# A change to a kernel

A Trainium2 kernel in raw Bass. Each change is traced through the code before it is run; then its result is given, and at the end why.

## The inputs

From the reference program:

~~~python
kernel_name = 'mk_conv_preact_d4_conv_nchw128_c5f77c'
~~~

The reference program's inputs, by name, type and shape:

~~~text
x: float32 [8, 128, 56, 56]
L0_conv_W_qkv: float32 [128, 384]
L0_conv_b_qkv: float32 [384]
L0_conv_lepe_w: float32 [128, 1, 3, 3]
L0_conv_lepe_b: float32 [128]
L0_conv_W_o: float32 [128, 128]
L0_conv_b_o: float32 [128]
L1_conv_gamma: float32 [128]
L1_conv_beta: float32 [128]
L1_conv_w_in: float32 [256, 128]
L1_conv_b_in: float32 [256]
L1_conv_w_ih: float32 [512, 256]
L1_conv_b_ih: float32 [512]
L1_conv_w_hh: float32 [512, 512]
L1_conv_b_hh: float32 [512]
L1_conv_w_out: float32 [128, 512]
L1_conv_b_out: float32 [128]
L2_conv_w3: float32 [128, 128, 3, 3]
L2_conv_w1: float32 [128, 128]
L2_conv_b: float32 [128, 128]
L3_conv_w1: float32 [128, 128, 3, 3]
L3_conv_w2: float32 [128, 128, 3, 3]
L3_conv_gamma1: float32 [128]
L3_conv_beta1: float32 [128]
L3_conv_mean1: float32 [128]
L3_conv_var1: float32 [128]
L3_conv_gamma2: float32 [128]
L3_conv_beta2: float32 [128]
L3_conv_mean2: float32 [128]
L3_conv_var2: float32 [128]
~~~

## The kernel

This version passes the check below. Parts that the changes do not touch are left out, as marked.

~~~python
import concourse.bass as bass
from concourse import mybir
from contextlib import ExitStack
F32 = mybir.dt.float32
F32R = mybir.dt.float32r
U32 = mybir.dt.uint32
ACT = mybir.ActivationFunctionType
ALU = mybir.AluOpType
AXX = mybir.AxisListType.X
B, C, H, W = 8, 128, 56, 56
HW = H * W
ROWS = 8
BLK = ROWS * W
NBLK = H // ROWS
GROUP = 4
GN_EPS = 1e-5
NWIN = 7
WIN = H // NWIN
P2 = NWIN * NWIN
W2 = WIN * WIN
HEADS = 8
HD = C // HEADS
TOPK = 4
# ... lines 24 to 29 stand in the diff
L = HW // SEG
WARM = 56
COLS = B * SEG
# ... lines 33 to 41 left out
def rsqrt_vector(e, r, v, tmp, done, d0):
# ... lines 43 to 45 left out
    e.tensor_tensor(tmp, v, r, ALU.mult).then_inc(done, 1)
# ... lines 47 to 53 left out
def rnn(nc, mk, a, X, bank, A, Bb, gn_tensor, gn_vector, gn_scalar, x1_dram, g_dram, s_gd, s_mvw, passed):
    CH = 2 * COLS
    with ExitStack() as ctx:
        sb, _, sem = mk(ctx)
# ... lines 58 to 69 left out
        pin = [sb(f"w_in_{k}", [C, RIN], F32R) for k in ("hi", "lo")]
        pih = [sb(f"w_ih_{k}", [128, NI, RH], F32R) for k in ("hi", "lo")]
        pout = [sb(f"w_out_{k}", [128, NH, C], F32R) for k in ("hi", "lo")]
        xa = sb("xa", [C, 2, COLS])
        xp = [sb(f"xa_{k}", [C, 2, 2, COLS], F32R) for k in ("hi", "lo")]
        tz = sb("tz", [128, 2, NI, CH])
        inp = sb("inp", [128, NI, CH])
        ip = [sb(f"inp_{k}", [128, 2, NI, CH], F32R) for k in ("hi", "lo")]
        h = sb("h", [128, 4, NH, COLS])
        hp = [sb(f"h_{k}", [128, 4, NH, COLS], F32R) for k in ("hi", "lo")]
# ... lines 80 to 107 left out
        def pre_product(pe, I, q):
# ... lines 109 to 111 left out
            for i in range(NI):
                ins = split_product(pe, bank[4 + q][:, i * CH:(i + 1) * CH], [w[:, i * 128:(i + 1) * 128] for w in pin],
                                    x, True, True)
            ins.then_inc(s_pre, 1)
        def y_product(pe, Y, q):
            pe.wait_ge(s_yd, Y + 1)
            pe.wait_ge(s_sp, Y * 2 + 6)
            for k in range(NH):
                ins = split_product(pe, bank[6 + q][:, 0:CH], [w[:, k, :] for w in pout],
                                    [v[:, 2 * q:2 * q + 2, k, :] for v in hp], k == 0, k == NH - 1)
            ins.then_inc(s_y, 1)
        def gates(pe, P, I, q, save):
            pe.wait_ge(s_inp, I + 3)
            for m in range(NH):
                pe.wait_ge(s_h, P * 8 + m + 1)
                for i in range(NI):
                    ins = split_product(pe, bank[m][:, 0:CH], [w[:, i, m * 128:(m + 1) * 128] for w in pih],
# ... lines 129 to 131 left out
        def step(pe, P, q, tt, prev, saved=None, restored=None, started=None):
            for m in range(NH):
# ... lines 134 to 137 left out
                for k in range(NH):
# ... lines 139 to 142 left out
                    ins = pe.matmul(bank[m][:, tt * COLS:(tt + 1) * COLS], w_hh[:, k, m * 128:(m + 1) * 128],
# ... lines 144 to 540 left out
BORDERS = 4
def zero_border(e, pad, done):
    for edge in (0, H + 1):
        e.memset(pad[:, :, edge, :].bitcast(F32), 0.0).then_inc(done, 1)
    for edge in (0, W + 1):
        e.memset(pad[:, :, 1:1 + H, edge:edge + 1].bitcast(F32), 0.0).then_inc(done, 1)
RB = 14
NRB = H // RB
TW = W // 2
PART = RB * W
PROD = RB * TW
# ... lines 552 to 556 left out
def split_points(dve, raw, tmp, u_hi, u_lo, done, d0):
    w = raw.rearrange("p (y x) c -> p y x c", y=3)
    even, both = tmp[:, 0:384].rearrange("p (y c) -> p y c", y=3), tmp[:, 384:1152].rearrange("p (y e c) -> p y e c", y=3, e=2)
    hi, lo = (u[:].rearrange("p (y s) c -> p y s c", y=3) for u in (u_hi, u_lo))
# ... lines 561 to 573 left out
def masked_conv(nc, mk, a, X, bank, A, Bb, gn_tensor, gn_vector, gn_scalar, s_gd, s_bst, s_mvw, image_stats, passed):
    NQ = NRB * B
    with ExitStack() as ctx:
        sb, _, sem = mk(ctx)
# ... lines 578 to 597 left out
        with nc.Block() as block:
# ... lines 599 to 604 left out
            def _(pool):
                def lo(q):
# ... lines 607 to 625 left out
            def _(act):
# ... lines 627 to 634 left out
                def hi(q):
# ... lines 636 to 662 left out
            def _(dve):
# ... lines 664 to 702 left out
                def part_stats(q):
                    n, b = divmod(q, NRB)
                    dve.wait_ge(s_x, q + 1)
                    for h in range(2):
                        ins = dve.bn_stats(stats[:, 2 * b + h, :], X[:, q * PART + h * PROD:q * PART + (h + 1) * PROD])
# ... lines 708 to 726 left out
            def _(pe):
                gn_tensor(pe, 1)
                pe.wait_ge(s_u, SPLIT_STEPS)
                for q in range(NQ):
# ... lines 731 to 734 left out
                    for j in ORDER:
                        for dy in range(3):
                            k = dy * 4 + SLOT[j]
                            at = slice(dy * TW, dy * TW + PROD)
                            ins = split_product(pe, bank[4 * (q % 2) + j][:, 0:PROD], (u_hi[:, k, :], u_lo[:, k, :]),
                                                (v[:, q % 3, 0, SLOT[j], at], v[:, q % 3, 1, SLOT[j], at]), dy == 0, dy == 2)
                        ins.then_inc(s_m, 1)
def conv_pair(nc, mk, a, X, bank, A, Bb, gn_tensor, gn_vector, gn_scalar, xblk, passed, s_gd, out):
    NQ = 2 * NRB * B
    with ExitStack() as ctx:
        sb, _, sem = mk(ctx)
# ... lines 746 to 750 left out
        u = [[sb(f"u{i}_{k}", [C, 12, C], F32R) for k in ("hi", "lo")] for i in (1, 2)]
# ... lines 752 to 776 left out
        with nc.Block() as block:
# ... lines 778 to 790 left out
            def _(pool):
# ... lines 792 to 796 left out
                def lo(q):
# ... lines 798 to 809 left out
            def _(act):
# ... lines 811 to 820 left out
                def hi(q):
# ... lines 822 to 931 left out
            def _(pe):
                gn_tensor(pe, 2)
                pe.wait_ge(s_u, SPLIT_STEPS)
                for q in range(NQ):
# ... lines 936 to 942 left out
                    for j in ORDER:
                        for dy in range(3):
                            k = dy * 4 + SLOT[j]
                            at = slice(dy * TW, dy * TW + PROD)
                            ins = split_product(pe, bank[4 * (q % 2) + j][:, 0:PROD], (u[i][0][:, k, :], u[i][1][:, k, :]),
                                                (v[:, q % 3, 0, SLOT[j], at], v[:, q % 3, 1, SLOT[j], at]), dy == 0, dy == 2)
                        ins.then_inc(s_m, 1)
def program(nc, a, out, last_stage=4):
    root = ExitStack()
    with root:
        def mk(ctx):
            def sb(n, s, d=F32):
                return ctx.enter_context(nc.sbuf_tensor(n, s, d))
            def ps(n, s, d=F32):
                return ctx.enter_context(nc.psum_tensor(n, s, d))
            def sem(n):
                return ctx.enter_context(nc.semaphore(n))
            return sb, ps, sem
        sb, psm, sem = mk(root)
        x_in = a["x"].rearrange("n c h w -> n c (h w)")
        x1_dram = nc.dram_tensor("x1_backup", [B, C, HW], F32, kind="Internal").ap()
        g_dram = nc.dram_tensor("first_gates", [PW, 128, NH * 2 * COLS], F32, kind="Internal").ap()
        v_dram = nc.dram_tensor("v_windows", [B * P2, W2, C], F32, kind="Internal").ap()
        s_root = sem("groupnorm_root")
        s_passed = sem("waits_passed")
        s_w4 = sem("group_matrix_loaded")
        X = sb("X", [C, B * HW + L])
        bank = [psm(f"bank{i}", [128, 512]) for i in range(8)]
# ... lines 971 to 983 left out
        def passed(e):
            e.sem_inc(s_passed, 1)
# ... lines 986 to 1011 left out
        def image_stats(e, n, done, stats=bn):
# ... lines 1013 to 1016 left out
            e.tensor_copy(mv[:, bass.ds(n, 1), :], mv1[:].unsqueeze(1)).then_inc(s_mvw, 1)
        def xblk(n, b):
            return X[:, bass.ds(n * HW + b * BLK, BLK)]
        with ExitStack() as c0:
# ... lines 1021 to 1026 left out
            im, iv, ir, it = (inorm[:, i:i + 1] for i in range(2, 6))
            s_w = sem("weights_loaded")
            s_padz = sem("pads_zero")
# ... lines 1030 to 1036 stand in the diff
            s_lg = sem("logits_product")
            s_tk = sem("topk_steps")
            s_row = sem("routes_ready")
            s_kg, s_vg = sem("keys_gathered"), [sem(f"values_gathered{i}") for i in range(3)]
            s_S = sem("scores_product")
            s_mx, s_ex, s_rd = sem("score_max"), sem("exp_done"), sem("sum_reciprocal")
            s_nP, s_nF = sem("probs_normalised"), sem("first_probs_normalised")
# ... lines 1044 to 1056 stand in the diff
            eoq, bq = sb("eo_scaled", [C, 2]), sb("bq_even_odd", [C, 2])
            b64 = sb("bias_sums", [C, 2])
            xsum = sb("window_sum", [C, P2])
            ident = sb("ident", [C, C])
# ... lines 1061 to 1067 stand in the diff
            lg = sb("lg", [P2, P2])
            m8 = sb("m8", [P2, 8])
            ix = sb("ix", [P2, 8], U32)
# ... lines 1071 to 1075 left out
            xb = PT[:, 0, 0:2 * BLK].rearrange("p (s k) -> p s k", s=2)
            nmx = sb("nmx", [C, 2, PAIRS])
# ... lines 1078 to 1098 stand in the diff
                    skip_runtime_bounds_check_because="positions among P2 values")[1]
            def input_stats(dve, m, b):
                dve.bn_stats(bni[:, b, :], xblk(m, b)).then_inc(s_ib, 1)
            def input_aggregate(dve, m):
                dve.wait_ge(s_ib, m * NBLK + NBLK)
                passed(dve)
# ... lines 1105 to 1108 left out
            def input_mean(dve, m):
# ... lines 1110 to 1113 left out
                dve.tensor_tensor(it, mi[:, 0:1], im, ALU.subtract).then_inc(s_id, 1)
                dve.wait_ge(s_id, d0 + 2)
                dve.scalar_tensor_tensor(iv, it, it, mi[:, 1:2], ALU.mult, ALU.add).then_inc(s_id, 1)
# ... lines 1117 to 1125 left out
            def input_scale(dve, m):
                d0 = m * IN_DVE
                dve.wait_ge(s_ir, m + 1)
                rsqrt_vector(dve, ir, iv, it, s_id, d0 + 4)
                dve.scalar_tensor_tensor(it, im, -1.0, ir, ALU.mult, ALU.mult).then_inc(s_id, 1)
# ... lines 1131 to 1136 stand in the diff
                e.dma_start(vg[64 * (r % 2):64 * (r % 2) + 64, slot, r // 2, :],
                            v_dram[bass.ds(source, 1)].rearrange("u k c -> (u k) c")).then_inc(s_vg[slot], 16)
            with nc.Block() as block:
                @block.sync
                def _(sp):
# ... lines 1142 to 1147 stand in the diff
                                     (vec[:, 5:6], a["b_q"])):
# ... lines 1149 to 1156 stand in the diff
                                         vst[:, b % 2, 0:3, :]).then_inc(s_vst[b % 2], 16)
                            sp.dma_start(v_dram[bass.ds(n * P2 + b * NWIN + 6, 1)].rearrange("u k c -> (u k) c"),
                                         vst[0:64, b % 2, 3, :]).then_inc(s_vst[b % 2], 16)
                        sp.wait_ge(s_tk, n * 3 + 4)
                        passed(sp)
                        sp.wait_ge(s_kg, (n * P2) + 1)
                        passed(sp)
                        sp.wait_ge(s_Tc, (n * P2) * 2 + 1)
                        passed(sp)
                        sp.dma_start(row[0:1, :], ix[:, 0:TOPK]).then_inc(s_row, 16)
                        sp.wait_ge(s_vst[0], n * (STORED * 4) + STORED * 4 + 16)
                        passed(sp)
                        sp.wait_ge(s_vst[1], n * (STORED * 3) + STORED * 3 + 16)
                        passed(sp)
                        sp.wait_ge(s_row, n * 16 + 32)
                        passed(sp)
                        sp.wait_ge(s_O, n * P2 + 3)
                        passed(sp)
                        def gather(w, slot):
                            idx = routes(sp, w)
                            sp.wait_ge(s_O, n * P2 + w + 1)
# ... lines 1178 to 1187 stand in the diff
                                     X[:, bass.ds(n * HW, HW)]).then_inc(s_bak, 16)
# ... lines 1189 to 1197 stand in the diff
                    pool.sem_inc(s_pV, 2)
# ... lines 1199 to 1205 stand in the diff
                        pool.wait_ge(s_k, n * NBLK + NBLK)
                        passed(pool)
                        def window(w, par):
                            pool.wait_ge(s_S, (n * P2 + w) * PAIRS)
                            passed(pool)
                            for r, i in enumerate(routes(pool, w)):
                                ins = pool.tensor_copy(kg[:, par, r * W2:(r + 1) * W2], kT[:, bass.ds(i * W2, W2)])
                            ins.then_inc(s_kg, 1)
                        def norm_first(w, par):
# ... lines 1215 to 1232 left out
                    pool.wait_ge(s_S, (B * P2 + 1) * PAIRS)
                @block.scalar
                def _(act):
                    def evac_act(act, n, b):
                        par = b % 2
                        act.wait_ge(s_pq, n * NBLK + b + 1)
                        act.wait_ge(s_S, n * P2 * PAIRS + PAIRS)
                        for i in range(2):
                            ins = act.activation(qT[:, b * NWIN:(b + 1) * NWIN, i * W2:(i + 1) * W2],
                                                 bank[4 * par][:, 0:BLK].rearrange("p (w k) -> p w k", k=W2), ACT.Identity,
                                                 bias=bq[:, i:i + 1], scale=eoq[:, i:i + 1])
                        ins.then_inc(s_q, 1)
                        act.wait_ge(s_pV, n * NBLK + b + 3)
                        act.wait_ge(s_vst[par], n * (STORED * (4 - par)) + STORED * (b // 2) + 16)
                        act.activation(vst[:, par, 0:3, :], bank[4 * par + 3][:, 0:384].rearrange("p (i c) -> p i c", c=C),
# ... lines 1248 to 1254 stand in the diff
                        act.wait_ge(s_O, n * P2 + 3)
                        for b in range(NBLK):
# ... lines 1257 to 1259 left out
                            xw = xblk(n, b).rearrange("p (r w c) -> p w r c", r=ROWS, c=WIN)
                            act.activation(xb[:, b % 2, :].rearrange("p (w r c) -> p w r c", r=ROWS, c=WIN), xw,
                                           ACT.Identity, bias=Bb[:, bass.ds(n, 1)], scale=A[:, bass.ds(n, 1)])\
                                .then_inc(s_xb, 1)
# ... lines 1264 to 1266 left out
                        def exps(w, par):
                            if not isinstance(w, int):
                                act.wait_ge(s_T, n * P2 + w)
                            for j in range(PAIRS):
                                act.wait_ge(s_mx, (n * P2 + w) * PAIRS + j + 2)
                                act.activation(Pr[:, par, j, :], bank[j][:, 0:KEYS], ACT.Exp,
                                               bias=nmx[:, par, j:j + 1], accum_out=den[:, par, j:j + 1])\
                                    .then_inc(s_ex, 1)
                        def turned(w, par):
                            act.wait_ge(s_T, n * P2 + w + 2)
                            act.wait_ge(s_O, n * P2 + w + 2)
                            for i in range(2):
                                act.activation(PT[:, par, i * 512:(i + 1) * 512], bank[4 + i][:], ACT.Copy)\
                                    .then_inc(s_Tc, 1)
# ... lines 1281 to 1286 stand in the diff
                        passed(act)
                        act.wait_ge(s_row, n * 16 + 32)
                        passed(act)
                        fourth(0, 0)
                        act.wait_ge(s_T, n * P2 + 1)
                        exps(0, 0)
                        with act.Fori(0, (P2 - 1) // 6) as k:
# ... lines 1294 to 1301 left out
                def _(dve):
                    dve.wait_ge(s_ldx[0], 16)
                    for b in range(NBLK):
                        input_stats(dve, 0, b)
                    input_aggregate(dve, 0)
# ... lines 1307 to 1328 stand in the diff
                            dve.wait_ge(s_xb, n * NBLK + b + 2)
                            dve.tensor_reduce(xsum[:, b * NWIN:(b + 1) * NWIN], xb[:, par, :]
                                              .rearrange("p (w k) -> p w k", k=W2), AXX, ALU.add).then_inc(s_qs, 1)
                            dve.wait_ge(s_pk, n * NBLK + b + 1)
                            if b == 0:
                                dve.wait_ge(s_kg, n * P2 + 1)
# ... lines 1335 to 1346 stand in the diff
                                .then_inc(s_ws, 1)
                        dve.wait_ge(s_lg, n + 1)
                        dve.tensor_scalar(lg[:], bank[1][0:P2, 0:P2], QSCALE / (W2 * W2), None, ALU.mult).then_inc(s_tk, 1)
                        dve.wait_ge(s_tk, n * 3 + 2)
                        passed(dve)
                        dve.max(m8[:], lg[:]).then_inc(s_tk, 1)
                        dve.wait_ge(s_tk, n * 3 + 3)
                        dve.wait_ge(s_row, n * 16 + 16)
                        passed(dve)
                        dve.max_index(ix[:], m8[:], lg[:]).then_inc(s_tk, 1)
                        def maxes(w, par):
                            for j in range(PAIRS):
                                dve.wait_ge(s_S, (n * P2 + w + 1) * PAIRS + j + 1)
                                dve.tensor_reduce(nmx[:, par, j:j + 1], bank[j][:, 0:KEYS], AXX, ALU.max, negate=True)\
# ... lines 1361 to 1376 stand in the diff
                            return dve.bn_stats(bn[:, b, :], xblk(n, b))
                        def second(w):
                            dve.wait_ge(s_om, n * P2 + w + 1)
                            at = slice(w % NWIN * W2, (w % NWIN + 1) * W2)
                            dve.scalar_tensor_tensor(oT[:, w // NWIN % 2, at], bank[6][:, W2:2 * W2], eo[:, 1:2],
                                                     oh[:], ALU.mult, ALU.add).then_inc(s_o, 1)
# ... lines 1383 to 1396 stand in the diff
                                out_stats(b)
                            if more and w in STATS_AT:
# ... lines 1399 to 1403 left out
                            if more and w == MEAN_AT:
# ... lines 1405 to 1407 left out
                        for w in range(P2):
                            par = w % 2
                            maxes(w, par)
                            dve.wait_ge(s_ex, (n * P2 + w) * PAIRS + 3)
                            dve.reciprocal(rden[:, par, 0:2], den[:, par, 0:2]).then_inc(s_rd, 1)
# ... lines 1413 to 1416 left out
                            dve.tensor_scalar(Pr[:, par, 3, :], Pr[:, par, 3, :], rden[:, par, 3:4], None, ALU.mult)\
                                .then_inc(s_nP, 1)
# ... lines 1419 to 1426 left out
                    with dve.Fori(0, B - 1) as n:
                        image(n, True)
                    image(B - 1, False)
                @block.tensor
                def _(pe):
# ... lines 1432 to 1441 stand in the diff
                                pe.wait_ge(s_ex, n * P2 * PAIRS + 1)
                            if b == 1:
                                pe.wait_ge(s_Tc, n * P2 * 2 + 1)
                                pe.wait_ge(s_o, n * P2 + 1)
                                pe.wait_ge(s_ev, n * NBLK + 1)
                            par = b % 2
                            xs = xb[:, par, :]
                            bq, bk, bv, bV = bank[4 * par:4 * par + 4]
                            pe.wait_ge(s_xb, n * NBLK + b + 2)
                            if b >= 2:
                                pe.wait_ge(s_q, n * NBLK + b - 1)
                                pe.wait_ge(s_k, n * NBLK + b - 1)
                                pe.wait_ge(s_v, n * NBLK + b - 1)
                                pe.wait_ge(s_V, n * NBLK + b)
                            pe.matmul(bq[:, 0:BLK], w_qkv[:, 0:C], xs, start=True, stop=True).then_inc(s_pq, 1)
                            pe.matmul(bk[:, 0:BLK], w_qkv[:, C:2 * C], xs, start=True, stop=True).then_inc(s_pk, 1)
# ... lines 1458 to 1460 left out
                            for i in range(4):
                                m = 128 if i < 3 else 64
                                ins = pe.matmul(bV[0:m, i * C:(i + 1) * C], xs[:, i * 128:i * 128 + m],
                                                w_qkv[:, 2 * C:3 * C], start=True, stop=True)
                            ins.then_inc(s_pV, 1)
                        pe.wait_ge(s_qs, (n + 1) * NBLK)
                        pe.wait_ge(s_q, n * NBLK + NBLK)
                        for i in range(2):
                            pe.matmul(bank[0][:, i * P2:(i + 1) * P2], w_qkv[:, i * C:(i + 1) * C], xsum[:],
# ... lines 1470 to 1496 stand in the diff
                            for j in range(PAIRS):
                                if not (isinstance(w, int) and w == 0):
                                    pe.wait_ge(s_ex, (n * P2 + w - 1) * PAIRS + j + 2)
                                pe.matmul(bank[j][:, 0:KEYS], qT[32 * j:32 * j + 32, w, :], kg[32 * j:32 * j + 32, par, :],
                                          start=True, stop=True).then_inc(s_S, 1)
                        def turn(w, par):
                            pe.wait_ge(s_nF, (n * P2 + w) * 2 + 1)
                            pe.wait_ge(s_Tc, (n * P2 + w) * 2 + 1)
                            for j in range(PAIRS):
                                if j == 2:
                                    pe.wait_ge(s_nF, (n * P2 + w) * 2 + 2)
                                if j == 3:
                                    pe.wait_ge(s_nP, n * P2 + w + 2)
                                for c in range(2):
                                    ins = pe.transpose(bank[4 + j // 2][:, (j % 2 * 2 + c) * C:(j % 2 * 2 + c + 1) * C],
                                                       Pr[:, par, j, c * C:(c + 1) * C], ident[:])
                            ins.then_inc(s_T, 1)
                        def attend(w, par, slot, third):
# ... lines 1515 to 1520 stand in the diff
                                                    vg[:, slot, c, 32 * j:32 * j + 32],
                                                    PT[:, par, (2 * j + c) * C:(2 * j + c + 1) * C],
                                                    start=(c == 0), stop=(c == 1))
                            ins.then_inc(s_O, 1)
                        scores(0, 0)
                        scores(1, 1)
                        turn(0, 0)
                        def fill(w):
# ... lines 1529 to 1540 stand in the diff
                            if more and w in (MEAN_AT, VAR_AT):
                                pe.wait_ge(s_ev, n * NBLK + b + 2)
                                if w == MEAN_AT:
# ... lines 1544 to 1572 left out
def kernel(**inputs):
# ... lines 1574 to 1576 left out
    def cols(v, n):
        return v.reshape(n, 128).T
    i = {k: np.asarray(v) for k, v in inputs.items()}
    ch = np.arange(128)
    one = np.float32(1)
    laid = {
        "x": i["x"],
# ... lines 1584 to 1590 stand in the diff
        "gamma": i["L1_conv_gamma"].reshape(128, 1),
        "beta": i["L1_conv_beta"].reshape(128, 1),
        "w_in": i["L1_conv_w_in"].T,
        "b_in": cols(i["L1_conv_b_in"], 2),
        "w_ih": i["L1_conv_w_ih"].T.reshape(2, 128, 512).transpose(1, 0, 2),
        "b_ih": cols(i["L1_conv_b_ih"], 4),
        "w_hh": i["L1_conv_w_hh"].T.reshape(4, 128, 512).transpose(1, 0, 2),
        "b_hh": cols(i["L1_conv_b_hh"], 4),
        "w_out": i["L1_conv_w_out"].T.reshape(4, 128, 128).transpose(1, 0, 2),
        "b_out": i["L1_conv_b_out"].reshape(128, 1),
        "w3": i["L2_conv_w3"].transpose(1, 2, 3, 0).reshape(128, 9, 128),
        "w1": i["L2_conv_w1"].T,
        "b2": i["L2_conv_b"],
        "c1": i["L3_conv_w1"].transpose(1, 2, 3, 0).reshape(128, 9, 128),
        "c2": i["L3_conv_w2"].transpose(1, 2, 3, 0).reshape(128, 9, 128),
        "g1": i["L3_conv_gamma1"].reshape(128, 1), "h1": i["L3_conv_beta1"].reshape(128, 1),
        "m1": i["L3_conv_mean1"].reshape(128, 1), "v1": i["L3_conv_var1"].reshape(128, 1),
# ... lines 1608 to 1613 stand in the diff
        "off_grid": ((ch[:, None] - ch[None, :]) % 4 != 0).astype(np.float32),
        "ones": np.full((128, 1), one),
# ... lines 1616 to 1618 left out
    for k, v in laid.items():
        v = np.ascontiguousarray(v)
        arrays[f"in_{k}"] = v
        aps[k] = nc.dram_tensor(f"in_{k}", v.shape, F32, kind="ExternalInput").ap()
# ... lines 1623 to 1626 left out
~~~

## The check

Each version is built for the chip and then run in the instruction-level simulator with its race detector on. The run must end, and the outputs must be finite and agree with the reference within bounds. A version can fail by a data race, a semaphore race, a deadlock, NaN or inf, wrong values, a read of memory that it has not written, or a refusal by the build. The simulator fills memory that was never written with NaN and refuses most reads of bytes that still belong to an earlier tile.

## Change 1, to the kernel above

~~~diff
--- before.py
+++ after.py
@@ -24,6 +24,9 @@
 KEYS = TOPK * W2
 PAIRS = HEADS // 2
 QSCALE = float(C) ** -0.5
+STRIP = 32
+STRIPS = C // STRIP
+STACK = 3 * STRIP
 RIN, RH = 256, 512
 NI, NH = RIN // 128, RH // 128
 SEG = 16
@@ -1030,7 +1033,7 @@
             s_xb = sem("xb_ready")
             s_pq, s_pk, s_pv, s_pV = sem("q_product"), sem("k_product"), sem("v_product"), sem("vtok_product")
             s_q, s_k, s_v, s_V = sem("q_ready"), sem("k_ready"), sem("v_ready"), sem("vtok_ready")
-            s_vh = sem("v_hi_ready")
+            s_rep = [sem(f"v_rows_stacked{i}") for i in range(2)]
             s_vst = [sem("v_stored_even"), sem("v_stored_odd")]
             s_qs, s_bq = sem("window_sums"), sem("query_bias_ready")
             s_wp, s_ws = sem("window_sums_product"), sem("window_sums_ready")
@@ -1044,13 +1047,14 @@
             s_T, s_Tc = sem("probs_turned"), sem("turned_copied")
             s_O, s_o, s_om = sem("attended_product"), sem("attended_ready"), sem("attended_half")
             s_out, s_ev = sem("out_product"), sem("out_added")
-            s_lp, s_la = sem("last_lepe_product"), sem("last_lepe_added")
+            s_lp, s_le = sem("lepe_product"), sem("lepe_copied")
             s_cst, s_cp = sem("consts_ready"), sem("consts_product")
             s_bak = sem("x1_saved")
             w_qkv = sb("w_qkv", [C, 3 * C])
             w_o = sb("w_o", [C, C])
-            lw = sb("lw", [C, 9])
-            w_tap = [sb(f"w_tap_{k}", [C, 9, C], F32R) for k in ("hi", "lo")]
+            lw = sb("lw", [STACK, 3 * STRIPS])
+            eye = sb("eye", [STACK, STRIP])
+            w_tap = sb("w_tap", [STACK, 3 * STRIPS, STRIP])
             vec = sb("vec", [C, 6])
             cb = sb("cb", [C, 2])
             eo = sb("eo", [C, 2])
@@ -1061,7 +1065,9 @@
             qT = sb("qT", [C, P2, 2 * W2])
             kT = sb("kT", [C, HW])
             oT = sb("oT", [C, 2, BLK])
-            vpad = [sb(f"vpad_{k}", [C, H + 2, W + 2], F32R) for k in ("hi", "lo")]
+            vpad = sb("vpad", [C, H + 2, W + 2])
+            vrow = sb("v_rows", [STACK, 2, STRIPS, ROWS, W + 2])
+            lp = sb("lepe", [C, 2, BLK])
             vst = sb("vst", [C, 2, 4, C])
             qs = sb("qs", [C, P2])
             ks = sb("ks", [C, P2])
@@ -1078,21 +1084,14 @@
             den = sb("den", [C, 2, PAIRS])
             rden = sb("rden", [C, 2, PAIRS])
             oh = sb("oh", [C, W2])
-            NW = 9
+            NW = 10
             STORED = 32
-            OUT_LAG, ADD_LAG = 2, 3
+            OUT_LAG, ADD_LAG = 3, 4
             STATS_AT = {13: 0, 15: 1, 20: 2, 22: 3, 27: 4, 29: 5, 30: 6}
-            MEAN_AT, VAR_AT = 32, 39
-            def lepe_steps():
-                at = {}
-                for b in range(NBLK - 1):
-                    last = (b + 1) * NWIN + OUT_LAG
-                    steps = range(3, last) if b == 0 else range(b * NWIN + ADD_LAG + 1, last)
-                    steps = [w for w in steps if w not in (MEAN_AT, VAR_AT)]
-                    for i, w in enumerate(steps):
-                        at[w] = (b, 27 * i // len(steps), 27 * (i + 1) // len(steps))
-                return at
-            LEPE_AT = lepe_steps()
+            MEAN_AT, VAR_AT = 33, 40
+            LEPE_AT = {NWIN * (b - 2) + 6 + dx: (b, dx) for b in range(2, NBLK) for dx in range(3)}
+            COPY_AT = {NWIN * (b - 2) + 9: b for b in range(2, NBLK)}
+            STACK_AT = {3: 2, 8: 3, 12: 4, 18: 5, 25: 6}
             def routes(e, w):
                 return nc.values_load_multi_w_load_instructions(
                     row[0:1, bass.ds(w * TOPK, TOPK)], engines=[e.engine], min_val=0, max_val=P2 - 1,
@@ -1131,6 +1130,8 @@
                 dve.tensor_copy(A[:, bass.ds(m, 1)], ir).then_inc(s_id, 1)
                 dve.wait_ge(s_id, d0 + 11)
                 dve.tensor_copy(Bb[:, bass.ds(m, 1)], it).then_inc(s_id, 1)
+            def by_row(t):
+                return t.rearrange("p (w r c) -> p r w c", r=ROWS, c=WIN)
             def following(n):
                 return nc.s_assert_within(n + 1, 1, B - 1, skip_runtime_bounds_check_because="n < B - 1 here")
             def fetch(e, source, r, slot):
@@ -1142,6 +1143,7 @@
                     sp.dma_start(group4[:], a["group4"]).then_inc(s_w4, 16)
                     sp.dma_start(X[:, 0:HW], x_in[0]).then_inc(s_ldx[0], 16)
                     for dst, src in ((w_qkv[:], a["w_qkv"]), (w_o[:], a["w_o"]), (lw[:], a["lepe_w"]),
+                                     (eye[:], a["eye"]),
                                      (vec[:, 0:3], a["b_qkv"]), (vec[:, 3:4], a["lepe_b"]), (vec[:, 4:5], a["b_o"]),
                                      (eo[:], a["even_odd"]),
                                      (ident[:], a["ident"]),
@@ -1149,8 +1151,19 @@
                         sp.dma_start(dst, src, allow_slow_non_contiguous=True).then_inc(s_w, 16)
                     for n in range(1, B):
                         sp.dma_start(X[:, n * HW:(n + 1) * HW], x_in[n]).then_inc(s_ldx[1], 16)
+                    def stack(n, b, dy):
+                        sp.dma_start(vrow[STRIP * dy:STRIP * dy + STRIP, b % 2].rearrange("p i r c -> p i (r c)"),
+                                     vpad[:, b * ROWS + dy:b * ROWS + dy + ROWS, :]
+                                     .rearrange("(i p) r c -> p i (r c)", p=STRIP)).then_inc(s_rep[b % 2], 16)
                     with sp.Fori(0, B) as n:
                         for b in range(NBLK):
+                            if 1 <= b <= 2:
+                                sp.wait_ge(s_v, n * NBLK + b + 1)
+                                passed(sp)
+                                sp.wait_ge(s_lp, n * NBLK + 1)
+                                passed(sp)
+                                for dy in range(3):
+                                    stack(n, b - 1, dy)
                             sp.wait_ge(s_V, n * NBLK + b + 2)
                             passed(sp)
                             sp.dma_start(v_dram[bass.ds(n * P2 + b * NWIN, 6)].rearrange("(i u) k c -> (u k) i c", u=2),
@@ -1178,10 +1191,17 @@
                             passed(sp)
                             for r in range(TOPK - 1):
                                 fetch(sp, idx[r] + n * P2, r, slot)
-                        with sp.Fori(0, P2 // 3) as k:
-                            for i in range(3):
-                                gather(k * 3 + i, i)
-                        gather(P2 - 1, (P2 - 1) % 3)
+                        for w in range(P2):
+                            for dy in range(3):
+                                if w - dy in STACK_AT:
+                                    b = STACK_AT[w - dy]
+                                    if dy == 0:
+                                        sp.wait_ge(s_lp, n * NBLK + b)
+                                        passed(sp)
+                                        sp.wait_ge(s_v, n * NBLK + min(b + 2, NBLK))
+                                        passed(sp)
+                                    stack(n, b, dy)
+                            gather(w, w % 3)
                         sp.wait_ge(s_ev, n * NBLK + NBLK + 1)
                         passed(sp)
                         sp.dma_start(x1_dram[bass.ds(n, 1)].rearrange("u c k -> (u c) k"),
@@ -1189,9 +1209,8 @@
                     sp.wait_ge(s_bak, 16 * B)
                 @block.gpsimd
                 def _(pool):
-                    for k in range(2):
-                        zero_border(pool, vpad[k][:].unsqueeze(1), s_padz)
-                    for sm in (s_xb, s_V, s_tk, s_kg, s_S, s_O, s_T, s_ev, s_nP, s_ex, s_o, s_Tc, s_mx):
+                    zero_border(pool, vpad[:].unsqueeze(1), s_padz)
+                    for sm in (s_lp, s_xb, s_V, s_tk, s_kg, s_S, s_O, s_T, s_ev, s_nP, s_ex, s_o, s_Tc, s_mx):
                         pool.sem_inc(sm, 1)
                     pool.sem_inc(s_O, 2)
                     pool.sem_inc(s_S, PAIRS - 1)
@@ -1199,7 +1218,7 @@
                     pool.sem_inc(s_vst[0], 16)
                     pool.sem_inc(s_vst[1], 16)
                     pool.sem_inc(s_row, 16)
-                    pool.wait_ge(s_cst, 21)
+                    pool.wait_ge(s_cst, 4)
                     with pool.Fori(0, B) as n:
                         pool.wait_ge(s_row, n * 16 + 32)
                         pool.wait_ge(s_q, n * NBLK + NBLK)
@@ -1248,7 +1267,7 @@
                                        ACT.Copy)
                         act.activation(vst[0:64, par, 3, :], bank[4 * par + 3][0:64, 384:512], ACT.Copy).then_inc(s_V, 1)
                     input_root(act, 0)
-                    act.wait_ge(s_cst, 21)
+                    act.wait_ge(s_cst, 4)
                     act.wait_ge(s_bq, 1)
                     with act.Fori(0, B) as n:
                         act.wait_ge(s_id, n * IN_DVE + IN_DVE)
@@ -1281,6 +1300,10 @@
                         def fourth(w, slot):
                             idx = routes(act, w)
                             fetch(act, idx[TOPK - 1] + n * P2, TOPK - 1, slot)
+                        act.wait_ge(s_o, n * P2 + 1)
+                        for b in range(2):
+                            act.wait_ge(s_lp, n * NBLK + b + 2)
+                            act.activation(by_row(lp[:, b, :]), bank[7 - b][:, 0:BLK], ACT.Copy).then_inc(s_le, 1)
                         act.wait_ge(s_vst[0], n * (STORED * 4) + STORED * 4 + 16)
                         passed(act)
                         act.wait_ge(s_vst[1], n * (STORED * 3) + STORED * 3 + 16)
@@ -1307,22 +1330,18 @@
                     dve.wait_ge(s_w, 16 * NW)
                     dve.tensor_scalar(eoq[:], eo[:], QSCALE, None, ALU.mult).then_inc(s_cst, 1)
                     dve.tensor_scalar(b64[:], vec[:, 0:2], float(W2), None, ALU.mult).then_inc(s_cst, 1)
-                    for k in range(9):
-                        dve.tensor_scalar(w_tap[0][:, k, :], w_o[:], lw[:, k:k + 1], None, ALU.mult).then_inc(s_cst, 1)
-                        dve.wait_ge(s_cst, 2 * k + 3)
-                        if k == 0:
-                            dve.tensor_scalar(bq[:], eoq[:], vec[:, 5:6], None, ALU.mult).then_inc(s_bq, 1)
-                        dve.scalar_tensor_tensor(w_tap[1][:, k, :], w_o[:], lw[:, k:k + 1],
-                                                 w_tap[0][:, k, :].bitcast(F32), ALU.mult, ALU.subtract)\
-                            .then_inc(s_cst, 1)
+                    dve.tensor_tensor(w_tap[:], eye[:].unsqueeze(1).to_broadcast([STACK, 3 * STRIPS, STRIP]),
+                                      lw[:].unsqueeze(2).to_broadcast([STACK, 3 * STRIPS, STRIP]), ALU.mult).then_inc(s_cst, 1)
+                    dve.wait_ge(s_cst, 1)
+                    dve.tensor_scalar(bq[:], eoq[:], vec[:, 5:6], None, ALU.mult).then_inc(s_bq, 1)
                     dve.tensor_tensor(cb[:, 0:1], vec[:, 2:3], vec[:, 3:4], ALU.add).then_inc(s_cst, 1)
                     input_mean(dve, 0)
                     input_var(dve, 0)
                     input_scale(dve, 0)
                     dve.wait_ge(s_cp, 1)
                     dve.tensor_tensor(cb[:, 1:2], bank[1][:, 0:1], vec[:, 4:5], ALU.add).then_inc(s_cst, 1)
-                    dve.wait_ge(s_cst, 22)
-                    dve.wait_ge(s_padz, 2 * BORDERS)
+                    dve.wait_ge(s_cst, 5)
+                    dve.wait_ge(s_padz, BORDERS)
                     def image(n, more):
                         for b in range(NBLK):
                             par = b % 2
@@ -1335,12 +1354,9 @@
                             dve.tensor_scalar(kT[:, b * BLK:(b + 1) * BLK], bank[4 * par + 1][:, 0:BLK], vec[:, 1:2],
                                               None, ALU.add).then_inc(s_k, 1)
                             dve.wait_ge(s_pv, n * NBLK + b + 1)
-                            vp = [v[:, 1 + b * ROWS:1 + (b + 1) * ROWS, 1:1 + W] for v in vpad]
-                            vps = bank[4 * par + 2][:, 0:BLK].rearrange("p (r c) -> p r c", c=W)
-                            dve.tensor_scalar(vp[0], vps, vec[:, 2:3], None, ALU.add).then_inc(s_vh, 1)
-                            dve.wait_ge(s_vh, n * NBLK + b + 1)
-                            dve.scalar_tensor_tensor(vp[1], vps, vec[:, 2:3], vp[0].bitcast(F32), ALU.add, ALU.subtract)\
-                                .then_inc(s_v, 1)
+                            dve.tensor_scalar(vpad[:, 1 + b * ROWS:1 + (b + 1) * ROWS, 1:1 + W],
+                                              bank[4 * par + 2][:, 0:BLK].rearrange("p (r c) -> p r c", c=W),
+                                              vec[:, 2:3], None, ALU.add).then_inc(s_v, 1)
                         for i, sums in enumerate((qs, ks)):
                             dve.wait_ge(s_wp, n * 2 + 2)
                             dve.tensor_scalar(sums[:], bank[0][:, i * P2:(i + 1) * P2], b64[:, i:i + 1], None, ALU.add)\
@@ -1361,16 +1377,12 @@
                                     .then_inc(s_mx, 1)
                         def add_out(b):
                             dve.wait_ge(s_out, n * NBLK + b + 1)
-                            args = (xblk(n, b), bank[7][:, 0:BLK])
-                            if b < NBLK - 1:
-                                ins = dve.scalar_tensor_tensor(*args, cb[:, 1:2], xblk(n, b), ALU.add, ALU.add)
-                            else:
-                                ins = dve.tensor_tensor(*args, xblk(n, b), ALU.add)
-                            ins.then_inc(s_ev, 1)
-                        def add_last_lepe():
-                            dve.wait_ge(s_lp, n + 1)
-                            dve.scalar_tensor_tensor(xblk(n, NBLK - 1), bank[7][:, 0:BLK], cb[:, 1:2], xblk(n, NBLK - 1),
-                                                     ALU.add, ALU.add).then_inc(s_la, 1)
+                            dve.scalar_tensor_tensor(xblk(n, b), bank[7][:, 0:BLK], cb[:, 1:2], xblk(n, b), ALU.add, ALU.add)\
+                                .then_inc(s_ev, 1)
+                        def copy_lepe(b):
+                            dve.wait_ge(s_lp, n * NBLK + b + 2)
+                            dve.wait_ge(s_o, n * P2 + (b - 1) * NWIN + 1)
+                            dve.tensor_copy(by_row(lp[:, b % 2, :]), bank[7][:, 0:BLK]).then_inc(s_le, 1)
                         def out_stats(b):
                             dve.wait_ge(s_ev, n * NBLK + b + 2)
                             passed(dve)
@@ -1383,14 +1395,18 @@
                         def attended(w):
                             dve.wait_ge(s_O, n * P2 + w + 4)
                             dve.wait_ge(s_o, n * P2 + w + 1)
-                            dve.tensor_scalar(oh[:], bank[6][:, 0:W2], eo[:, 0:1], None, ALU.mult).then_inc(s_om, 1)
+                            if w % NWIN == 0:
+                                dve.wait_ge(s_le, n * NBLK + w // NWIN + 1)
+                            at = slice(w % NWIN * W2, (w % NWIN + 1) * W2)
+                            dve.scalar_tensor_tensor(oh[:], bank[6][:, 0:W2], eo[:, 0:1], lp[:, w // NWIN % 2, at],
+                                                     ALU.mult, ALU.add).then_inc(s_om, 1)
                             second(w)
                         def between(w):
                             if w >= 2:
                                 attended(w - 2)
                             b, lag = divmod(w - NWIN, NWIN)
-                            if w == 0:
-                                add_last_lepe()
+                            if w in COPY_AT:
+                                copy_lepe(COPY_AT[w])
                             if b >= 0 and lag == ADD_LAG:
                                 add_out(b)
                             if b >= 0 and lag == ADD_LAG + 1:
@@ -1432,10 +1448,10 @@
                     pe.wait_ge(s_w4, 16)
                     input_mean_tensor(pe, 0)
                     input_var_tensor(pe, 0)
-                    pe.wait_ge(s_cst, 21)
+                    pe.wait_ge(s_cst, 4)
                     pe.matmul(bank[1][:, 0:1], w_o[:], cb[:, 0:1], start=True, stop=True).then_inc(s_cp, 1)
-                    pe.wait_ge(s_cst, 22)
-                    pe.wait_ge(s_padz, 2 * BORDERS)
+                    pe.wait_ge(s_cst, 5)
+                    pe.wait_ge(s_padz, BORDERS)
                     def image(n, more):
                         for b in range(NBLK):
                             if b == 0:
@@ -1470,27 +1486,30 @@
                                       start=True, stop=True).then_inc(s_wp, 1)
                         pe.wait_ge(s_V, n * NBLK + NBLK + 1)
                         pe.wait_ge(s_v, n * NBLK + NBLK)
-                        def lepe(b, i0, i1, last):
-                            for i in range(i0, i1):
-                                k, part = divmod(i, 3)
-                                dy, dx = divmod(k, 3)
-                                at = (slice(None), slice(b * ROWS + dy, b * ROWS + dy + ROWS), slice(dx, dx + W))
-                                ins = pe.matmul(bank[7][:, 0:BLK], w_tap[part // 2][:, k, :], vpad[part % 2][at],
-                                                start=(i == 0), stop=(last and i == 26))
-                            return ins
+                        def lepe(b, dx, to):
+                            if dx == 0:
+                                loads = 4 - b % 2
+                                pe.wait_ge(s_rep[b % 2], (n * loads + b // 2 + 1) * 48)
+                            for i in range(STRIPS):
+                                ins = pe.matmul(to[STRIP * i:STRIP * i + STRIP, 0:BLK], w_tap[:, dx * STRIPS + i, :],
+                                                vrow[:, b % 2, i, :, dx:dx + W], start=(dx == 0), stop=(dx == 2))
+                            if dx == 2:
+                                ins.then_inc(s_lp, 1)
                         def out(b):
                             pe.wait_ge(s_o, n * P2 + (b + 1) * NWIN + 1)
-                            alone = b == NBLK - 1
-                            if alone:
+                            if b + 2 < NBLK:
+                                pe.wait_ge(s_le, n * NBLK + b + 3)
+                            else:
                                 pe.wait_ge(s_ev, n * NBLK + b + 1)
-                            pe.matmul(bank[7][:, 0:BLK], w_o[:], oT[:, b % 2, :]
-                                      .rearrange("p (w r c) -> p r w c", r=ROWS, c=WIN), start=alone, stop=True)\
+                            pe.matmul(bank[7][:, 0:BLK], w_o[:], by_row(oT[:, b % 2, :]), start=True, stop=True)\
                                 .then_inc(s_out, 1)
-                        lepe(NBLK - 1, 0, 6, False)
+                        for dx in range(3):
+                            lepe(0, dx, bank[7])
                         pe.wait_ge(s_k, n * NBLK + NBLK)
                         pe.wait_ge(s_ws, n * 2 + 2)
                         pe.matmul(bank[1][0:P2, 0:P2], qs[:], ks[:], start=True, stop=True).then_inc(s_lg, 1)
-                        lepe(NBLK - 1, 6, 27, True).then_inc(s_lp, 1)
+                        for dx in range(3):
+                            lepe(1, dx, bank[6])
                         pe.wait_ge(s_tk, n * 3 + 2)
                         def scores(w, par):
                             pe.wait_ge(s_kg, n * P2 + w + 2)
@@ -1515,6 +1534,8 @@
                             pe.wait_ge(s_Tc, (n * P2 + w) * 2 + 3)
                             pe.wait_ge(s_vg[slot], (n * (17 if slot == 0 else 16) + third) * 64 + 64)
                             pe.wait_ge(s_o, n * P2 + w + 1)
+                            if isinstance(w, int) and w == 0:
+                                pe.wait_ge(s_le, n * NBLK + 2)
                             for j in range(PAIRS):
                                 for c in range(2):
                                     ins = pe.matmul(bank[6][32 * j:32 * j + 32, 0:C],
@@ -1529,12 +1550,12 @@
                             if more and w - 1 in (MEAN_AT, VAR_AT):
                                 pe.wait_ge(s_id, following(n) * IN_DVE + (1 if w - 1 == MEAN_AT else 4))
                             if w in LEPE_AT:
-                                b, i0, i1 = LEPE_AT[w]
-                                if i0 == 0 and b == 0:
-                                    pe.wait_ge(s_la, n + 1)
-                                elif i0 == 0:
-                                    pe.wait_ge(s_ev, n * NBLK + b + 1)
-                                lepe(b, i0, i1, False)
+                                b, dx = LEPE_AT[w]
+                                if b == 2 and dx == 0:
+                                    pe.wait_ge(s_le, n * NBLK + 2)
+                                elif dx == 0:
+                                    pe.wait_ge(s_ev, n * NBLK + b - 1)
+                                lepe(b, dx, bank[7])
                             b, lag = divmod(w - NWIN, NWIN)
                             if b >= 0 and lag == OUT_LAG:
                                 out(b)
@@ -1584,7 +1605,7 @@
         "w_qkv": i["L0_conv_W_qkv"],
         "b_qkv": cols(i["L0_conv_b_qkv"], 3),
         "b_q": i["L0_conv_b_qkv"][0:128].reshape(128, 1),
-        "lepe_w": i["L0_conv_lepe_w"].reshape(128, 9),
+        "lepe_w": i["L0_conv_lepe_w"].reshape(4, 32, 3, 3).transpose(2, 1, 3, 0).reshape(96, 12),
         "lepe_b": i["L0_conv_lepe_b"].reshape(128, 1),
         "w_o": i["L0_conv_W_o"],
         "b_o": i["L0_conv_b_o"].reshape(128, 1),
@@ -1608,6 +1629,7 @@
         "g2": i["L3_conv_gamma2"].reshape(128, 1), "h2": i["L3_conv_beta2"].reshape(128, 1),
         "m2": i["L3_conv_mean2"].reshape(128, 1), "v2": i["L3_conv_var2"].reshape(128, 1),
         "ident": np.eye(128, dtype=np.float32),
+        "eye": np.tile(np.eye(32, dtype=np.float32), (3, 1)),
         "group4": (ch[:, None] // GROUP == ch[None, :] // GROUP).astype(np.float32) / np.float32(GROUP),
         "even_odd": np.stack([ch // HD % 2 == 0, ch // HD % 2 == 1], 1).astype(np.float32),
         "on_grid": ((ch[:, None] - ch[None, :]) % 4 == 0).astype(np.float32),
~~~

### Trace

1. Hunks in order.
   - Constants STRIP 32, STRIPS 4, STACK 96.
   - Semaphores: `s_vh` and `s_la` go; `s_rep[2]` and `s_le` arrive; `s_lp` changes meaning.
   - Buffers: `lw` [96,12], `eye` [96,32], `w_tap` [96,12,32], one F32 `vpad`, `vrow` [96,2,4,8,58], `lp` [128,2,448].
   - Schedule tables and lags; NW 10; `by_row`.
   - SP: `eye` load, `stack` DMAs, unrolled gather loop.
   - Pool: one border, an initial `s_lp` increment.
   - ACT: two LePE copies from banks 7 and 6.
   - DVE: constants, `vpad` write, `add_out`, `copy_lepe`, `attended`.
   - PE: `lepe`, `out`, and waits in `attend` and `fill`.
   - Host: `lepe_w` layout and `eye`.

2. Are the weights right? `reshape(4, 32, 3, 3).transpose(2, 1, 3, 0).reshape(96, 12)` puts (dy,p) on rows and dx*4+i on columns. `w_tap[row, dx*4+i, c]` is eye[row%32, c] times that value. The contraction over 96 rows sums dy for channel 32i+c, and dx is the moving slice `dx:dx + W`. Values agree. The bias cb[:,0] = b_v + lepe_b was there before; LePE now enters `oh`, hence `oT`, hence `w_o`, which equals the old folded form.

3. Constants. The load list has w_qkv, w_o, lw, eye, three vec slices, eo, ident and vec 5:6, so ten; NW = 10. `s_cst` counts eoq 1, b64 2, w_tap 3, cb0 4, cb1 5, so waits 4 and 5 fit, and `dve.wait_ge(s_cst, 1)` covers eoq before bq. One zero_border makes four increments: BORDERS.

4. PSUM groups. `lepe` issues four M=32 outputs at partitions 0, 32, 64, 96, with dx outermost. Does the second strip's `start` clear the first? The Trainium skill puts the zero region at bank by written quadrant, so each strip has its own. Between dx=0 and dx=2 of one block, does another matmul use bank 7? LEPE_AT: 6-8 b=2, 13-15 b=3, 20-22, 27-29, 34-36. `out` comes at 7b+10: 10, 17, 24, 31, 38, 45. MEAN is 33, VAR 40. No overlap.

5. Bank 7 handoffs.
   - Fill 6: lepe(2) waits `s_le` ≥ 7n+2, both ACT copies.
   - DVE between(9): copy_lepe(2) waits `s_lp` ≥ 7n+4 = 1 + three lepes.
   - Fill 10: out(0) waits `s_le` ≥ 7n+3; between(11) adds, `s_ev` = 7n+2.
   - Fill 13: lepe(3) waits `s_ev` ≥ 7n+2.
   - Fill 31: out(3); 32 add; 33 mean waits `s_ev` ≥ 7n+5; fill 34 waits `s_id`, then lepe(6) waits `s_ev` ≥ 7n+5.
   - out(4) at 38 needs `s_le` 7n+7; out(5) needs `s_ev` 7n+6.
   Every count lands on the intended event. PE fill(w) waits on DVE between(w-1) or earlier and, for the copies and adds, DVE between(w) on fill(w-1), the same spacing the old out/add pair used; the mean and var steps wait on fill(w) of their own w, as before, so no cycle is introduced.

6. Bank 6. lepe(1) writes it after `s_v` ≥ 7n+7, when DVE has finished every V read there. ACT reads `bank[7 - b]`, and attend(0) waits `s_le` ≥ 7n+2. Bank 7 was emptied by `s_V` ≥ 7n+8 first.

7. `lp` reuse. copy_lepe(2) overwrites slot 0 after `s_o` ≥ 49n+8, windows 0-6 finished. Window 14 (first of block 2) waits `s_le` ≥ 7n+3. ACT's writes for the next image wait `s_o` ≥ 49n+1, all earlier windows. ACT's two `s_le` increments precede DVE's because lepe(2) itself waits for them; no wait can be met by another increment.

8. `vrow`. Block b is restacked after `s_lp` ≥ 7n+b, meaning lepes 0..b-2 are done. `s_rep` rises 48 per block, 4 or 3 blocks per image; the wait `(n * loads + b // 2 + 1) * 48` is a full total, and the next fill of that slot is not issued until the lepe that consumed the last one. So the skill's warning about two DMAs sharing a semaphore does not bite here. Rows for b=0 reach row 9, which block 1 writes; `s_v` ≥ 7n+2 covers it. Block 6 uses min(8,7)=7 and the zero border. Borders: DVE waits `s_padz` before any `s_v`.

9. Can the next image overwrite `vpad` during a stack read? DVE's copy_lepe(6) waits for lepe(6), which waited for `s_rep`; block 5 went likewise. Closed.

10. Deadlock on SP? At w=12 it waits `s_lp` 7n+4 (fill 8); at 18, fill 15; at 25, fill 22. Gathers up to w-1 are already issued, enough for those fills. Stack 2 goes out at w=3..5, before fill 6 needs it; the last at 25..27, before 34. During the block phase SP needs `s_V` of block b, which depends on stores of b-2 at most, and at b = 1 and 2 also `s_v` of block b and `s_lp` ≥ 7n+1, the lepes of earlier images. ACT waits for lepe(0) and (1) before `fourth(0, 0)`; neither lepe needs that fetch.

11. The stack DMA source is `"(i p) r c -> p i (r c)"` on SBUF: dim 1 steps 32 partitions. The Trainium skill's DMA page warns that this form builds and runs but on silicon takes the partition from dim 0 alone. Does that fail this check? In the tensor's own flat indexing the access covers exactly 128 partitions of `vpad`, matching [32,4,464] on both sides. The check is the build plus the simulator, and the Trainium skill does not say that the simulator models the chip's reading; the page says that it builds. This stays open and is the largest risk: if modelled, a 32-row step leaves the tensor inside the partition, an out-of-bounds read.

12. Operands. ACT and DVE copy a 2-D PSUM slice into a 4-D `by_row` view with equal element counts; the ISA legality is plain (fp32, one PSUM input), though a builder shape check is not shown. The unrolled gather loads 49 route sets on SP; register recycling is not shown. Space shrinks: a 13456-byte pad and about 7.7 KB of taps leave, about 18.5 KB of `vrow` and `lp` come in.

13. The tails of `fill` and `between` past w=48 are left out, so where out(6) is issued cannot be read.

14. Weighing: synchronisation, banks and values close everywhere. The riskiest new access is the `stack` DMA; its ordering closes with `pe.wait_ge(s_rep[b % 2], ...)`, and its partition form is a silicon hazard that may not be seen by the check. The forecast is a pass, held with moderate confidence; the rival is an out-of-bounds read or a build refusal at that DMA.

Verdict before the run: it passes the check (chance of passing: 60 in 100).

### Result

The version was refused by the build.

~~~text
AssertionError: Cannot rearrange SBTensorHandle or PSumTensorHandle across different partitions
  line 1646, in kernel: program(nc, aps, out, LAST_STAGE)
  line 1141, in program: @block.sync
  line 1166, in _: stack(n, b - 1, dy)
  line 1157, in stack: .rearrange("(i p) r c -> p i (r c)", p=STRIP)).then_inc(s_rep[b % 2], 16)
~~~

## Trying a fix

Step 11 of the trace names this access. The message refuses `"(i p) r c -> p i (r c)"` in `stack`, because it splits the 128 partitions of `vpad` into dimensions `p` and `i`. A repair needs one DMA per 32-partition strip, and the `s_rep` wait must count 12 DMAs, 192.

~~~diff
--- before.py
+++ after.py
@@ -1153,7 +1153,8 @@
                         sp.dma_start(X[:, n * HW:(n + 1) * HW], x_in[n]).then_inc(s_ldx[1], 16)
                     def stack(n, b, dy):
-                        sp.dma_start(vrow[STRIP * dy:STRIP * dy + STRIP, b % 2].rearrange("p i r c -> p i (r c)"),
-                                     vpad[:, b * ROWS + dy:b * ROWS + dy + ROWS, :]
-                                     .rearrange("(i p) r c -> p i (r c)", p=STRIP)).then_inc(s_rep[b % 2], 16)
+                        for i in range(STRIPS):
+                            sp.dma_start(vrow[STRIP * dy:STRIP * dy + STRIP, b % 2, i, :, :],
+                                         vpad[STRIP * i:STRIP * i + STRIP, b * ROWS + dy:b * ROWS + dy + ROWS, :])\
+                                .then_inc(s_rep[b % 2], 16)
                     with sp.Fori(0, B) as n:
                         for b in range(NBLK):
@@ -1490,5 +1491,5 @@
                             if dx == 0:
                                 loads = 4 - b % 2
-                                pe.wait_ge(s_rep[b % 2], (n * loads + b // 2 + 1) * 48)
+                                pe.wait_ge(s_rep[b % 2], (n * loads + b // 2 + 1) * (3 * STRIPS * 16))
                             for i in range(STRIPS):
                                 ins = pe.matmul(to[STRIP * i:STRIP * i + STRIP, 0:BLK], w_tap[:, dx * STRIPS + i, :],
~~~

Each DMA now takes one contiguous partition range and both sides are [32, 8, 58], so no view crosses partitions. Twelve completions of 16 make 192 per block, and the wait asks for the full total, at most 6144. The build stopped before the unrolled gathers and the `by_row` copies, whose register use and unequal view shapes remain unproven. Those hidden risks are the main doubt; a pass is still likelier. Chance of passing: 72 in 100.

The patched version passed the check.

The run confirms that the split cures the fault and that the wait for 192 is met; the patched version was not run on a chip. It issues four DMAs per `dy` in place of one. "A repair needs one DMA per 32-partition strip" is too strong: a copy of `vpad` in DRAM could be regrouped instead. The unrolled gathers and `by_row` copies, "unproven" in the forecast, passed too.

## Why change 1 failed

The deciding rule is the builder's own, and the message states it: a rearrange of an `SBTensorHandle` or `PSumTensorHandle`, as `vpad` is in this raw Bass kernel, may not regroup its partition dim. The Trainium skill's page on DMA says such an SBUF pattern builds and runs but mis-addresses; here the rearrange call itself is refused. Before the change the tap matmuls read `vpad` in place, all partitions through `slice(None)`, so no regrouping was asked for.

On a chip. The build refuses this version, so no program exists and nothing reaches a chip.

The trace in hindsight. Step 11 stopped at the right line and called it the largest risk, but left it open for the wrong reason: "the page says that it builds". It rested on the page's wording for whether this builder accepts the call, and asked only whether the simulator models the chip. It also counted that the access "covers exactly 128 partitions", which does not bear on a split of dim 0. Step 14 named "a build refusal at that DMA" as a rival, yet ranked it below a pass.

The printed code gave a hint. The other printed rearranges of SBUF or PSUM tiles keep `p` first and whole, as in `"p (y x) c -> p y x c"` and `"p (w r c) -> p r w c"`. Regrouping of a leading dim, such as `"(i u) k c -> (u k) i c"`, is done on `v_dram`.

The refusal came before the waits and counts of steps 5 to 10 could matter. The patched version keeps them, apart from the factor 48 in step 8, which becomes 192, and its pass showed no second fault.

To carry over. When a change adds a rearrange of an SBUF or PSUM tile, for a DMA or for any other use, check that it leaves the partition dim whole and first; a split such as `(i p) ... -> p i ...` belongs on a DRAM tensor or, for a DMA, in separate DMAs, whose semaphore counts must then be recounted.
